# A change to a kernel

A Trainium2 kernel in Tile for eight cores. Each change is traced through the code before it is run; then its result is given, and at the end why.

## The inputs

From the reference program:

~~~python
kernel_name = 'mk_conv_seq_d2_conv_nhwc64_3f072b'
~~~

The reference program's inputs, by name, type and shape, before any split over the cores:

~~~text
x: bfloat16 [2, 256, 64, 64]
L0_conv_w_theta: bfloat16 [128, 256]
L0_conv_b_theta: bfloat16 [128]
L0_conv_w_phi: bfloat16 [128, 256]
L0_conv_b_phi: bfloat16 [128]
L0_conv_w_g: bfloat16 [128, 256]
L0_conv_b_g: bfloat16 [128]
L0_conv_w_out: bfloat16 [256, 128]
L0_conv_b_out: bfloat16 [256]
L1_conv_norm1_g: bfloat16 [256]
L1_conv_norm1_b: bfloat16 [256]
L1_conv_qkv_w: bfloat16 [768, 256]
L1_conv_qkv_b: bfloat16 [768]
L1_conv_rpb_table: bfloat16 [225, 8]
L1_conv_proj_w: bfloat16 [256, 256]
L1_conv_proj_b: bfloat16 [256]
L1_conv_gaze_w: bfloat16 [9, 9, 1, 256]
L1_conv_gaze_b: bfloat16 [256]
L1_conv_norm2_g: bfloat16 [256]
L1_conv_norm2_b: bfloat16 [256]
L1_conv_fc1_w: bfloat16 [1024, 256]
L1_conv_fc1_b: bfloat16 [1024]
L1_conv_fc2_w: bfloat16 [256, 1024]
L1_conv_fc2_b: bfloat16 [256]
~~~

## The kernel

This version passes the check below.

~~~python
import numpy as np
import ml_dtypes
import concourse.bass as bass
from concourse import mybir
from concourse.kernels.custom_comms.mesh import tile_mesh_allgather_device, tile_mesh_alltoall_device
BF = mybir.dt.bfloat16
F32 = mybir.dt.float32
ALU = mybir.AluOpType
AF = mybir.ActivationFunctionType
AX = mybir.AxisListType
GROUPS = [list(range(8))]
UNIT = 904
RATE = 430
SWITCH = 107
LAG = 200
LO, HI = 1e-30, 1e30
def input_shard_spec():
    return {"L1_conv_gaze_w": (None, None, None, ("core_a", "core_b", "hbm"))}
def _perm_tables():
    ident = np.eye(128, dtype=np.float32)
    J = np.zeros((128, 128), np.float32)
    for par in range(2):
        for x in range(64):
            nx, wx = divmod(x, 8)
            J[par * 64 + 63 - (wx * 8 + nx), par * 64 + x] = 1
    return np.stack([ident, J], axis=1).astype(ml_dtypes.bfloat16)
def kernel(tc, ins, outs):
    nc = tc.nc
    with nc.allow_non_contiguous_dma("layout loads"), nc.allow_low_precision("bf16 compute"):
        _Kernel(tc, ins, outs).run()
class _Kernel:
    def __init__(self, tc, ins, outs):
        self.tc, self.nc, self.ins, self.out = tc, tc.nc, ins, outs[0]
    def run(self):
        tc = self.tc
        from contextlib import ExitStack
        with ExitStack() as st:
            P = lambda **k: st.enter_context(tc.tile_pool(**k))
            self.c1 = P(name="c1", bufs=1)
            self.w2 = P(name="w2", bufs=2)
            self.w4 = P(name="w4", bufs=4)
            self.dr = P(name="dr", bufs=1, space=bass.MemoryType.DRAM)
            self.ps = P(name="ps", bufs=2, space=bass.MemoryType.PSUM)
            self.pa = P(name="pa", bufs=1, space=bass.MemoryType.PSUM)
            self.rr = 0
            self.only = None
            self.first = []
            self.tail = False
            self.chains = []
            self.credit = 0.0
            self.now = 0.0
            self.clk = {}
            self.banks = [0.0, 0.0]
            self.used = 0
            self.kv = [[], []]
            self.kvt = [None, None]
            self.a0 = [None, None]
            self.L = [dict(b=0), dict(b=1)]
            PE, ACT, DVE = mybir.EngineType.PE, mybir.EngineType.Activation, mybir.EngineType.DVE
            self.setup_a()
            self.theta(0)
            for _ in self.proj_chunk(0):
                pass
            with tc.manual_schedule(engines={PE, ACT, DVE}):
                self.body()
    def body(self):
        parts = [(0, 0, 4), (0, 4, 2), (0, 6, 2), (1, 0, 4), (1, 4, 2), (1, 6, 2)]
        ev = {k[:2]: dict(done=False, t=0.0) for k in parts}
        pj = self.chain(self.proj_gen())
        sc = self.chain(self.setup_c(), pj)
        po = self.chain(self.proj_own(), pj)
        th = self.chain(self.theta_gen(1), po)
        s00 = self.chain(self.stage1(0, 0, 4), ev[0, 0], sc)
        k00 = self.chain(self.keys_queries(0, 0, 4), s00)
        sd = self.chain(self.setup_d(), sc, th)
        s04 = self.chain(self.stage1(0, 4, 2), ev[0, 4], sc)
        k04 = self.chain(self.keys_queries(0, 4, 2), s04)
        s06 = self.chain(self.stage1(0, 6, 2, send=0), ev[0, 6], sc, s04)
        k06 = self.chain(self.keys_queries(0, 6, 2), s06)
        self.sent = [dict(done=False, t=0.0) for b in range(2)]
        c0 = self.chain(self.conv(0), self.sent[0])
        a0 = self.chain(self.attn(0), k00, k04, k06)
        p0 = [self.chain(self.proj(0, q), a0, c0, pri=1) for q in range(2)]
        s10 = self.chain(self.stage1(1, 0, 4), ev[1, 0], s06, pri=1)
        s14 = self.chain(self.stage1(1, 4, 2), ev[1, 4], s10, pri=0)
        k10 = self.chain(self.keys_queries(1, 0, 4), s10, a0, pri=2)
        s16 = self.chain(self.stage1(1, 6, 2, send=0), ev[1, 6], s10, pri=0)
        k14 = self.chain(self.keys_queries(1, 4, 2), s14, a0, pri=3)
        m0 = [self.chain(self.mlp_h(0, q), ev[1, 6], p0[q], pri=1) for q in range(2)]
        self.first, self.gelus = [s14, *p0, *m0], [*p0, *m0]
        k16 = self.chain(self.keys_queries(1, 6, 2), s16, pri=2)
        a1 = self.chain(self.attn(1), k10, k14, k16, *m0, pri=2)
        c1 = self.chain(self.conv(1), self.sent[1], c0, pri=1)
        for q in range(2):
            self.chain(self.mlp_o(0, q), m0[q], pri=5)
        for q in range(2):
            p = self.chain(self.proj(1, q), a1, c1, pri=0)
            h = self.chain(self.mlp_h(1, q), p, pri=1)
            self.chain(self.mlp_o(1, q), h, pri=2 * q)
        self.stream(parts, ev, {1: [pj], 3: [po, sc, th]})
        self.tail = True
        self.drain()
    def chain(self, gen, *after, pri=0):
        c = dict(gen=gen, after=after, done=False, t=0.0, ready=0.0, last=None, pri=pri, hold=False)
        self.chains.append(c)
        return c
    def able(self, c):
        return all(d["done"] for d in c["after"])
    def start_time(self, c):
        return max([c["ready"]] + [d["t"] for d in c["after"]])
    def advance(self, c, now):
        self.used = 0
        try:
            cost = c["gen"].send(c["last"])
        except StopIteration:
            c["done"] = True
            self.chains.remove(c)
            return 0
        t = now
        tb = None
        for k, v in cost.items():
            if k == "lat":
                t += v
            elif k in ("until", "hold"):
                pass
            elif k == "bg":
                self.clk["pool"] = max(self.clk.get("pool", 0), t) + v
            else:
                if k == "pe" and self.tail:
                    v *= 1.2
                t = max(self.clk.get(k, 0), t) + v
                self.clk[k] = t
                if k != "pe" and tb is None:
                    tb = t
        c["hold"] = cost.get("hold", False)
        for _ in range(self.used):
            self.banks.pop(0)
            self.banks.append(tb or t)
        c["t"] = c["last"] = t
        c["ready"] = cost.get("until", t + LAG)
        return cost.get("pe", 0)
    def step(self, rate):
        self.now += UNIT
        self.credit = min(self.credit + rate, 700.0)
        first = True
        while self.credit > 0:
            for c in self.chains:
                if (self.able(c) and self.start_time(c) <= self.now and self.banks[0] <= self.now + 200
                        and self.clk.get("dve", 0) <= self.now + 1200):
                    break
            else:
                return
            if first:
                self.credit -= SWITCH
            first = False
            self.credit -= self.advance(c, self.now)
    def drain(self, only=None):
        while self.chains:
            cs = [c for c in self.chains if self.able(c) and (only is None or c in only)]
            if not cs:
                break
            t = max(min(self.start_time(c) for c in cs), self.clk.get("pe", 0))
            c = min((c for c in cs if self.start_time(c) <= t), key=lambda c: c["pri"])
            self.keep_warm(self.start_time(c))
            self.advance(c, self.start_time(c))
    def keep_warm(self, until):
        n = int((until - self.clk.get("pe", 0) - 150) / 60)
        if not self.tail or n < 4:
            return
        p = self.ps.tile([128, 512], F32, tag="ox", name="warm")
        for _ in range(min(n, 60)):
            self.nc.tensor.matmul(p[:, 0:128], self.ident, self.ident, start=True, stop=True)
        self.clk["pe"] = until
    def bank(self, dtype=F32):
        if self.only is not None:
            return self.only
        n = 512 if dtype == F32 else 1024
        self.used += 1
        if not self.tail:
            return self.ps.tile([128, n], dtype, tag="ox", name="ox")
        self.rr += 1
        which = self.rr % 3
        if which == 0:
            return self.ps.tile([128, n], dtype, tag="ox", name="ox")
        if which == 1:
            return self.pa.tile([128, n], dtype, tag="acc%d" % (self.rr // 3 % 2), name="oxa")
        return self.ps.tile([128, n], dtype, tag="S", name="oxs")
    def transposes(self, blocks, evac):
        nc = self.nc
        t = self.bank(BF)
        for i, a in enumerate(blocks):
            nc.tensor.transpose(t[:, i * 128:(i + 1) * 128], a, self.ident)
        evac(t[:, :len(blocks) * 128])
    def setup_a(self):
        nc, ins, c1 = self.nc, self.ins, self.c1
        tab = nc.inline_tensor(_perm_tables(), name="permtab")
        pt = c1.tile([128, 2, 128], BF, name="permt")
        nc.scalar.dma_start(out=pt[:], in_=tab[:, :, :])
        self.ident, self.J = pt[:, 0, :], pt[:, 1, :]
        wn = {}
        for nm in ("theta", "phi", "g"):
            wn[nm] = c1.tile([128, 256], BF, name="wn_" + nm)
            nc.scalar.dma_start(out=wn[nm][:], in_=ins["L0_conv_w_" + nm][:, :])
        self.bbc = {}
        for nm in ("theta", "phi"):
            t = c1.tile([128, 128], BF, name="bbc_" + nm)
            nc.scalar.dma_start(out=t[:], in_=ins["L0_conv_b_" + nm][:].partition_broadcast(128))
            self.bbc[nm] = t
        t = c1.tile([128, 1], BF, name="bg")
        nc.scalar.dma_start(out=t[:], in_=ins["L0_conv_b_g"][:].unsqueeze(1))
        self.load_x()
        self.load_w()
        self.setup_b()
        self.mhalf = c1.tile([128, 4], F32, name="mhalf")
        nc.vector.memset(self.mhalf[:], -0.5)
        self.wT = {}
        for nm in ("theta", "phi", "g"):
            wt = c1.tile([128, 2, 128], BF, name="wt_" + nm)
            self.transposes([wn[nm][:, k * 128:(k + 1) * 128] for k in range(2)],
                            lambda p, wt=wt: nc.vector.tensor_copy(wt[:].rearrange("p a b -> p (a b)"), p))
            self.wT[nm] = wt
        self.bg = c1.tile([128, 1], F32, name="bg32")
        nc.vector.tensor_copy(self.bg[:], t[:])
    def load_x(self):
        nc = self.nc
        pid = nc.sync.partition_id()
        xs = self.ins["x"].rearrange("b (k p) h w -> b p k h w", p=128)
        xt = [self.c1.tile([128, 2, 8, 64], BF, name="xo%d" % b) for b in range(2)]
        for k in range(2):
            nc.sync.dma_start(out=xt[0][:, k], in_=xs[0][:, k, bass.ds(pid * 8, 8), :])
        self.xo = [t[:].rearrange("p k h w -> p k (h w)") for t in xt]
        self.xk = []
        xk = self.c1.tile([128, 8, 2, 512], BF, tag="big", name="xk")
        for q in range(8):
            t = xk[:, q]
            nc.sync.dma_start(out=t, in_=xs[0][:, :, q * 8:(q + 1) * 8, :].rearrange("p k h w -> p k (h w)"))
            self.xk.append(t)
        for k in range(2):
            nc.sync.dma_start(out=xt[1][:, k], in_=xs[1][:, k, bass.ds(pid * 8, 8), :])
    def theta(self, b):
        for _ in self.theta_gen(b):
            pass
    def theta_gen(self, b):
        nc = self.nc
        if b == 0:
            self.thT = []
        thT = self.c1.tile([128, 8, 128], BF, name="thT%d" % b)
        self.thT.append(thT)
        xo = self.xo[b]
        for half in range(2):
            p = self.bank()
            for h in range(4):
                for k in range(2):
                    r = half * 4 + h
                    for d in range(2):
                        nc.tensor.matmul(p[d * 64:d * 64 + 64, h * 128:(h + 1) * 128], xo[:, k, r * 64:(r + 1) * 64],
                                         self.wT["theta"][:, k, :], start=(k == 0), stop=(k == 1))
            nc.vector.tensor_tensor(thT[:, half * 4:half * 4 + 4], p[:].rearrange("p (a c) -> p a c", a=4),
                                    self.bbc["theta"][:].unsqueeze(1).to_broadcast([128, 4, 128]), ALU.add)
            yield dict(pe=430, dve=600)
    def keys_values(self, x, ph, g):
        nc = self.nc
        p = self.bank()
        for i in range(4):
            for k in range(2):
                nc.tensor.matmul(p[:, i * 128:(i + 1) * 128], x[:, k, i * 128:(i + 1) * 128],
                                 self.wT["phi"][:, k, :], start=(k == 0), stop=(k == 1))
        nc.vector.tensor_tensor(ph, p[:].rearrange("p (a c) -> p a c", a=4),
                                self.bbc["phi"][:].unsqueeze(1).to_broadcast([128, 4, 128]), ALU.add)
        yield dict(pe=430, dve=600, until=0)
        p = self.bank()
        for k in range(2):
            nc.tensor.matmul(p[:], self.wT["g"][:, k, :], x[:, k, :], start=(k == 0), stop=(k == 1))
        nc.vector.memset(g[:, :, 64:65], 1.0)
        nc.vector.tensor_scalar(g[:, :, 0:64], p[:].rearrange("p (a c) -> p a c", a=8), self.bg[:], None, ALU.add)
        yield dict(pe=430, dve=680, until=0)
    def proj_chunk(self, q):
        if q == 0:
            self.kv0 = self.c1.tile([128, 8, 1032], BF, tag="kv0", name="kv0")
            self.kvt[0] = self.kv0
        kv = self.kv0[:, q]
        ph = kv[:, 0:512].rearrange("p (a c) -> p a c", a=4)
        g = kv[:, 512:1032].rearrange("p (a c) -> p a c", a=8)
        self.kv[0].append((ph, g))
        yield from self.keys_values(self.xk[q], ph, g)
    def proj_gen(self):
        for q in range(1, 8):
            yield from self.proj_chunk(q)
    def proj_own(self):
        own = self.c1.tile([128, 1032], BF, name="kvown")
        yield from self.keys_values(self.xo[1], own[:, 0:512].rearrange("p (a c) -> p a c", a=4),
                                   own[:, 512:1032].rearrange("p (a c) -> p a c", a=8))
        ev = self.c1.tile([128, 8, 1032], BF, tag="big", name="kvall")
        self.kvt[1] = ev
        tile_mesh_allgather_device(self.tc, ev[:], own[:], "R p f -> S p R f", replica_groups=GROUPS)
        for q in range(8):
            self.kv[1].append((ev[:, q, 0:512].rearrange("p (a c) -> p a c", a=4),
                               ev[:, q, 512:1032].rearrange("p (a c) -> p a c", a=8)))
    def stream(self, parts, ev, need):
        nc = self.nc
        units = [(p, u) for p in parts for u in range(32 * p[2] // 4)]
        pend = []
        acc = {}
        def av(p, u, P):
            b, r0, nr = p
            npr = 4 // nr
            if u == 0:
                acc[p] = [self.pa.tile([128, nr, 65], F32, tag="acc%d" % r, name="acc") for r in range(2)]
            for pr in range(npr):
                for j in range(2):
                    h = (u * npr + pr) * 2 + j
                    g = self.kv[b][h // 8][1]
                    for nt in range(nr):
                        for r in range(2):
                            nc.tensor.matmul(acc[p][r][:, nt, :], P[r * 64:(r + 1) * 64, j, (pr * nr + nt) * 128:(pr * nr + nt + 1) * 128],
                                             g[r * 64:(r + 1) * 64, h % 8, :], start=(h == 0 and nt == 0),
                                             stop=(h == 63 and nt == nr - 1), skip_group_check=True)
            if u == 8 * nr - 1:
                self.finish_part(p, acc.pop(p), ev[p[:2]])
        for n, (p, u) in enumerate(units):
            b, r0, nr = p
            npr = 4 // nr
            if u == 0:
                if need.get(parts.index(p)):
                    self.drain(need[parts.index(p)])
                if r0 == 0:
                    self.a0[b] = self.c1.tile([128, 8, 65], F32, name="a0_%d" % b)
                    self.L[b]["oT"] = self.c1.tile([128, 8, 64], BF, name="oT%d" % b)
            rate = 300 if n < 32 else RATE
            S = self.ps.tile([128, 2, 512], F32, tag="S", name="S")
            for pr in range(npr):
                for r in range(2):
                    h = (u * npr + pr) * 2 + r
                    ph = self.kv[b][h // 8][0]
                    nc.tensor.matmul(S[:, r, pr * nr * 128:(pr + 1) * nr * 128], ph[r * 64:(r + 1) * 64, (h % 8) // 2, :],
                                     self.thT[b][r * 64:(r + 1) * 64, r0:r0 + nr].rearrange("p a c -> p (a c)"), start=True, stop=True)
            P = self.w4.tile([128, 2, 512], BF, name="P")
            nc.scalar.activation(P[:].rearrange("p a c -> p (a c)"), S[:].rearrange("p a c -> p (a c)"), AF.Exp)
            pend.append((p, u, P))
            if len(pend) > 2:
                av(*pend.pop(0))
            if not any(q == 8 * o[2] - 1 for o, q, _ in pend[:2]) or n == len(units) - 1:
                self.step(rate)
            else:
                self.now += UNIT
                self.credit += rate
        for it in pend:
            av(*it)
    def finish_part(self, p, acc, event):
        nc = self.nc
        b, r0, nr = p
        rs = slice(r0, r0 + nr)
        a0 = self.a0[b]
        nc.vector.tensor_copy(a0[:, rs], acc[0][:])
        nc.vector.tensor_tensor(a0[:, rs], a0[:, rs], acc[1][:], ALU.add)
        self.normalise(b, rs)
        if r0 == 0:
            self.ok = self.c1.tile([128, 2, 8], BF, tag="ok", name="ok")
        nc.vector.tensor_scalar(self.ok[:, 0, rs], a0[:, rs, 64], LO, None, ALU.is_ge)
        nc.vector.tensor_scalar(self.ok[:, 1, rs], a0[:, rs, 64], HI, None, ALU.is_le)
        event["done"] = True
        event["t"] = self.clk["dve"] = max(self.clk.get("dve", 0), self.now) + 1200
    def normalise(self, b, rs):
        nc = self.nc
        rl = self.w2.tile([128, 8, 1], F32, name="rl")
        nc.vector.reciprocal(rl[:, rs], self.a0[b][:, rs, 64:65])
        nc.vector.tensor_tensor(self.L[b]["oT"][:, rs, :], self.a0[b][:, rs, 0:64],
                                rl[:, rs].to_broadcast([128, rs.stop - rs.start, 64]), ALU.mult)
    def count(self):
        nc = self.nc
        t = self.bank()
        nc.tensor.matmul(t[0:1, 0:16], self.onec[:], self.ok[:].rearrange("p a c -> p (a c)"), start=True, stop=True)
        self.flag = self.c1.tile([1, 1], mybir.dt.int32, tag="flag", name="flag")
        cnt = self.w2.tile([1, 1], F32, name="cnt")
        nc.vector.tensor_reduce(cnt[:], t[0:1, 0:16], AX.X, ALU.add)
        nc.vector.tensor_copy(self.flag[:], cnt[:])
    def guard(self, b):
        tc, nc, c1 = self.tc, self.nc, self.c1
        kv = self.kvt[b]
        for c in list(self.chains):
            while c["hold"] and not c["done"]:
                self.advance(c, self.now)
        val = nc.values_load(self.flag[0:1, 0:1], min_val=0, max_val=2048)
        with tc.If(val < 2048):
            w = self.ps.tile([128, 512], F32, tag="ox", name="gw")
            thr = c1.tile([128, 128], BF, tag="gthr", name="thr")
            m = c1.tile([128, 1], F32, tag="gm", name="m")
            mt = c1.tile([128, 1], F32, tag="gmt", name="mt")
            mb = c1.tile([128, 1], BF, tag="gmb", name="mb")
            mr = c1.tile([1, 128], BF, tag="gmr", name="mr")
            s = c1.tile([128, 65], F32, tag="gs65", name="s65")
            P = c1.tile([128, 512], BF, tag="gP", name="gP")
            kc = c1.tile([128, 1032], BF, tag="gkc", name="kc")
            chunk = lambda q: nc.vector.tensor_copy(kc[:], kv[:, bass.ds(q, 1), :].rearrange("p a c -> p (a c)"))
            with tc.For_i(0, 8) as i:
                nc.vector.tensor_copy(thr[:], self.thT[b][:, bass.ds(i, 1), :].rearrange("p a c -> p (a c)"))
                nc.vector.memset(m[:], -3.0e38)
                nc.vector.memset(s[:], 0.0)
                with tc.For_i(0, 8) as q:
                    chunk(q)
                    for r in range(2):
                        h = slice(r * 64, (r + 1) * 64)
                        nc.tensor.matmul(w[:], thr[h, :], kc[h, 0:512], start=True, stop=True)
                        nc.vector.tensor_reduce(mt[:], w[:], AX.X, ALU.max)
                        nc.vector.tensor_tensor(m[:], m[:], mt[:], ALU.max)
                nc.vector.tensor_scalar(mb[:], m[:], -1.0, None, ALU.mult)
                nc.tensor.matmul(w[0:1, 0:128], mb[:], self.ident, start=True, stop=True)
                nc.vector.tensor_copy(mr[:], w[0:1, 0:128])
                with tc.For_i(0, 8) as q:
                    chunk(q)
                    for r in range(2):
                        h = slice(r * 64, (r + 1) * 64)
                        for a in range(4):
                            o = w[:, a * 128:(a + 1) * 128]
                            nc.tensor.matmul(o, kc[h, a * 128:(a + 1) * 128], thr[h, :], start=(a == 0), stop=False, skip_group_check=True)
                            nc.tensor.matmul(o, self.ones[:], mr[:], start=False, stop=True, skip_group_check=True)
                        nc.scalar.activation(P[:], w[:], AF.Exp)
                        for a in range(4):
                            g = 512 + (2 * a + r) * 65
                            nc.tensor.matmul(w[:, 0:65], P[:, a * 128:(a + 1) * 128], kc[:, g:g + 65], start=(a == 0), stop=(a == 3))
                        nc.vector.tensor_tensor(s[:], s[:], w[:, 0:65], ALU.add)
                nc.vector.tensor_copy(self.a0[b][:, bass.ds(i, 1), :].rearrange("p a c -> p (a c)"), s[:])
            self.normalise(b, slice(0, 8))
            self.only = w
            for r0 in (0, 4):
                for _ in self.stage1(b, r0, 4):
                    pass
            for r0, nr in self.L[b].get("kq", ()):
                for _ in self.keys_queries(b, r0, nr):
                    pass
            self.only = None
    def col(self, name, n):
        t = self.c1.tile([128, n], BF, name="cb_" + name)
        self.nc.sync.dma_start(out=t[:], in_=self.ins[name][:].rearrange("(k p) -> p k", p=128))
        return t
    def bcast(self, name, off, n):
        t = self.c1.tile([128, n], BF, name="bc_" + name)
        self.nc.sync.dma_start(out=t[:], in_=self.ins[name][off:off + n].partition_broadcast(128))
        return t
    def setup_b(self):
        nc, ins, c1 = self.nc, self.ins, self.c1
        dma = nc.sync.dma_start
        self.kbd = [c1.tile([128, 2, 8, 4, 64], BF, name="kbd%d" % b) for b in range(2)]
        self.hmask = c1.tile([128, 4], F32, name="hmask")
        nc.vector.memset(self.hmask[:], 0.0)
        for hh in range(4):
            nc.vector.memset(self.hmask[hh * 32:hh * 32 + 32, hh:hh + 1], 1.0)
        self.kbm = c1.tile([128, 2, 4], F32, name="kbm")
        self.vbd = c1.tile([128, 8, 4, 64], BF, name="vbd")
        nc.gpsimd.memset(self.vbd[:], 0.0)
        self.img = c1.tile([128, 72, 32], BF, name="img")
        nc.gpsimd.memset(self.img[:], 0.0)
        wz = c1.tile([32, 10, 128], BF, name="wz")
        nc.gpsimd.memset(wz[:], 0.0)
        gw = ins["L1_conv_gaze_w"]
        for dy in range(9):
            dma(out=wz[:, dy, 59:68], in_=gw[dy, :, 0, :].rearrange("w c -> c w"))
        wd = self.dr.tile([32, 10, 128], BF, name="wd")
        dma(out=wd[:], in_=wz[:])
        self.TW = c1.tile([128, 160, 64], BF, name="TW")
        wda = wd[:]
        for a in range(2):
            src = bass.AP(wda.tensor, wda.offset + a * 128, [[1, 64], [256, 160], [1, 64]])
            dma(out=self.TW[a * 64:(a + 1) * 64], in_=src)
        tb = c1.tile([8, 225], BF, name="tb")
        dma(out=tb[:], in_=ins["L1_conv_rpb_table"].rearrange("i h -> h i"))
        td = self.dr.tile([8, 225], BF, name="td")
        dma(out=td[:], in_=tb[:])
        bm = c1.tile([128, 8, 64], BF, name="bm")
        tda = td[:]
        te = self.dr.tile([8, 120, 8], BF, name="te")
        dma(out=te[:], in_=bass.AP(tda.tensor, tda.offset, [[1, 8], [15, 120], [1, 8]]))
        tea = te[:]
        for wp in range(2):
            for ny in range(8):
                src = bass.AP(tea.tensor, tea.offset + ny * 8, [[960, 8], [120, 8], [1, 64]])
                dma(out=bm[wp * 64 + ny * 8: wp * 64 + ny * 8 + 8], in_=src)
        self.biasT = c1.tile([128, 8, 64], BF, name="biasT")
        nc.gpsimd.tensor_copy(self.biasT[:], bm[:, :, ::-1])
    def load_w(self):
        nc, ins, c1 = self.nc, self.ins, self.c1
        dma = nc.sync.dma_start
        self.wo = c1.tile([128, 2, 128], BF, tag="hT0", name="wo_n")
        dma(out=self.wo[:], in_=ins["L0_conv_w_out"].rearrange("(k p) c -> p k c", p=128))
        self.qn = c1.tile([128, 6, 256], BF, tag="PT", name="qkv_n")
        dma(out=self.qn[:], in_=ins["L1_conv_qkv_w"].rearrange("(k p) c -> p k c", p=128))
        self.pn = c1.tile([128, 2, 256], BF, tag="x2b0", name="proj_n")
        dma(out=self.pn[:], in_=ins["L1_conv_proj_w"].rearrange("(k p) c -> p k c", p=128))
        self.f1 = c1.tile([128, 8, 256], BF, tag="x1_1", name="fc1_n")
        dma(out=self.f1[:], in_=ins["L1_conv_fc1_w"].rearrange("(k p) c -> p k c", p=128))
        self.f2 = c1.tile([128, 2, 1024], BF, tag="vs1", name="fc2_n")
        dma(out=self.f2[:], in_=ins["L1_conv_fc2_w"].rearrange("(k p) c -> p k c", p=128))
        self.bo = self.bcast("L0_conv_b_out", 0, 256)
        self.pb = c1.tile([1, 256], BF, name="pb")
        dma(out=self.pb[:], in_=ins["L1_conv_proj_b"][:].unsqueeze(0))
        self.onec = c1.tile([128, 1], BF, name="onec")
        nc.vector.memset(self.onec[:], 1.0)
        self.ones = c1.tile([1, 128], BF, name="ones")
        nc.vector.memset(self.ones[:], 1.0)
        self.vb = self.bcast("L1_conv_qkv_b", 512, 256)
        self.cols = {n: self.col(n, k) for n, k in (("L1_conv_norm1_g", 2), ("L1_conv_norm1_b", 2), ("L1_conv_norm2_g", 2),
                                                    ("L1_conv_norm2_b", 2), ("L1_conv_qkv_b", 6), ("L1_conv_gaze_b", 2),
                                                    ("L1_conv_fc1_b", 8), ("L1_conv_fc2_b", 2))}
    def setup_c(self):
        nc, c1 = self.nc, self.c1
        tr = lambda n: dict(pe=54 * n, dve=60 + 65 * n)
        self.woT = c1.tile([128, 256], BF, name="woT")
        self.transposes([self.wo[:, k, :] for k in range(2)], lambda p: nc.vector.tensor_copy(self.woT[:], p))
        yield tr(2)
        self.qkvT = c1.tile([128, 2, 768], BF, name="qkvT")
        for k in range(2):
            self.transposes([self.qn[:, o, k * 128:(k + 1) * 128] for o in range(6)],
                            lambda p, k=k: nc.vector.tensor_copy(self.qkvT[:, k, :], p))
            yield tr(6)
        f = {}
        for n, t in self.cols.items():
            f[n] = c1.tile(list(t.shape), F32, name="cf_" + n)
            nc.vector.tensor_copy(f[n][:], t[:])
        self.g1, self.b1, self.g2, self.b2 = (f["L1_conv_norm%d_%s" % (i, c)] for i in (1, 2) for c in "gb")
        self.qkvb = f["L1_conv_qkv_b"]
        for ch in range(2):
            nc.vector.tensor_scalar(self.kbm[:, ch], self.hmask[:], self.qkvb[:, 2 + ch:3 + ch], None, ALU.mult)
        self.ab = c1.tile([128, 2], F32, name="ab")
        nc.vector.tensor_tensor(self.ab[:], f["L1_conv_gaze_b"][:], self.qkvb[:, 4:6], ALU.add)
        self.f1b, self.f2b = f["L1_conv_fc1_b"], f["L1_conv_fc2_b"]
        yield dict(dve=800)
    def setup_d(self):
        nc, c1 = self.nc, self.c1
        tr = lambda n: dict(pe=54 * n, dve=60 + 65 * n)
        self.projT = c1.tile([128, 2, 256], BF, name="projT")
        self.projTp = c1.tile([128, 2, 256], BF, name="projTp")
        for k in range(2):
            self.transposes([self.pn[:, o, k * 128:(k + 1) * 128] for o in range(2)],
                            lambda p, k=k: nc.vector.tensor_copy(self.projT[:, k, :], p))
            yield tr(2)
            self.transposes([self.pn[:, o, k::2] for o in range(2)],
                            lambda p, k=k: nc.vector.tensor_copy(self.projTp[:, k, :], p))
            yield tr(2)
        self.fc1T = c1.tile([128, 2, 1024], BF, name="fc1T")
        for k in range(2):
            self.transposes([self.f1[:, o, k * 128:(k + 1) * 128] for o in range(8)],
                            lambda p, k=k: nc.vector.tensor_copy(self.fc1T[:, k, :], p))
            yield tr(8)
        self.fc2T = c1.tile([128, 8, 256], BF, name="fc2T")
        for o in range(2):
            self.transposes([self.f2[:, o, k * 128:(k + 1) * 128] for k in range(8)],
                            lambda p, o=o: nc.vector.tensor_copy(self.fc2T[:, :, o * 128:(o + 1) * 128],
                                                                 p.rearrange("p (k c) -> p k c", k=8)))
            yield tr(8)
    def rstd(self, mv, n):
        nc = self.nc
        rs = self.w4.tile([128, 2], F32, name="rs")
        ve = self.w4.tile([128, 2], F32, name="ve")
        nc.vector.tensor_scalar(ve[:, 0:n], mv[:, 0:n, 1], 1e-5, None, ALU.add)
        nc.gpsimd.tensor_tensor(rs[:, 0:n], ve[:, 0:n], self.mhalf[:, 0:n], ALU.pow)
        return rs
    def ln_stats(self, xin):
        nc = self.nc
        n = xin.shape[1]
        st = self.w4.tile([128, 2, 6], F32, name="st")
        mv = self.w4.tile([128, 2, 2], F32, name="mv")
        for t in range(n):
            nc.vector.bn_stats(st[:, t, :], xin[:, t, :])
        for t in range(n):
            nc.vector.bn_aggr(mv[:, t, :], st[:, t, :])
        return mv, self.rstd(mv, n)
    def ln_apply(self, xin, mv, rs):
        nc = self.nc
        n = xin.shape[1]
        xn = self.w4.tile([128, 2, 256], BF, name="xn")
        for t in range(n):
            nc.vector.tensor_scalar(xn[:, t, :], xin[:, t, :], mv[:, t, 0:1], rs[:, t:t + 1], ALU.subtract, ALU.mult)
        return xn
    def channels_psum(self, xn, n):
        nc = self.nc
        p = self.bank(BF)
        for k in range(2):
            for t in range(n):
                o, i = p[:, (k * n + t) * 128:(k * n + t + 1) * 128], xn[:, t, k * 128:(k + 1) * 128]
                if self.only is None:
                    nc.tensor.transpose(o, i, self.ident)
                else:
                    nc.tensor.matmul(o, i, self.ident, start=True, stop=True)
        return p
    def l1_alloc(self, b):
        c1, L = self.c1, self.L[b]
        L["x1"] = c1.tile([128, 4, 256], F32, tag="x1_%d" % b, name="x1")
        L["xT"] = c1.tile([128, 2, 8, 64], BF, name="xT_%d" % b)
        L["xW"] = c1.tile([128, 2, 8, 8, 8], BF, name="xW_%d" % b)
        L["qT"] = c1.tile([128, 2, 8, 8, 8], BF, name="qT_%d" % b)
        L["vs"] = [(0, c1.tile([128, 8, 8, 32], BF, tag="vs%d" % b, name="vs"))]
        L["vr"] = {}
    def stage1(self, b, r0, nr, send=None):
        nc, L = self.nc, self.L[b]
        if "xT" not in L:
            self.l1_alloc(b)
        xo, oT, xT, xW, qT = self.xo[b], L["oT"][:].rearrange("p a c -> p (a c)"), L["xT"], L["xW"], L["qT"]
        t0, n = r0 // 2, nr // 2
        rows = slice(r0, r0 + nr)
        p = self.bank()
        for i in range(n):
            sl = slice((t0 + i) * 128, (t0 + i + 1) * 128)
            nc.tensor.matmul(p[:, i * 256:(i + 1) * 256], oT[:, sl], self.woT[:], start=True, stop=False, skip_group_check=True)
            for k in range(2):
                nc.tensor.matmul(p[:, i * 256 + k * 128:i * 256 + (k + 1) * 128], xo[:, k, sl], self.ident,
                                 start=False, stop=(k == 1), skip_group_check=True)
        x1 = L["x1"][:, t0:t0 + n]
        nc.vector.tensor_tensor(x1, p[:, 0:n * 256].rearrange("p (a c) -> p a c", a=n),
                                self.bo[:].unsqueeze(1).to_broadcast([128, n, 256]), ALU.add)
        mv, rs = self.ln_stats(x1)
        if send is not None and self.only is None:
            self.count()
        yield dict(pe=214 * n, dve=170 + 640 * n, pool=500)
        xn = self.ln_apply(x1, mv, rs)
        yield dict(dve=330 * n)
        p = self.channels_psum(xn, n)
        for k in range(2):
            nc.vector.tensor_scalar(xT[:, k, rows].rearrange("p r (w n) -> p r n w", w=8),
                                    p[:, k * n * 128:(k + 1) * n * 128].rearrange("p (r n w) -> p r n w", r=nr, n=8),
                                    self.g1[:, k:k + 1], self.b1[:, k:k + 1], ALU.mult, ALU.add)
        yield dict(pe=108 * n, dve=120 + 270 * n)
        for rp in range(r0, r0 + nr, 2):
            p = self.bank()
            for i in range(2):
                for k in range(2):
                    for d in range(2):
                        nc.tensor.matmul(p[d * 64:d * 64 + 64, i * 256:(i + 1) * 256], xT[:, k, rp + i, :],
                                         self.qkvT[:, k, 512:768], start=(k == 0), stop=(k == 1))
            off, vs = [v for v in L["vs"] if v[0] <= rp][-1]
            nc.vector.tensor_tensor(vs[:, :, rp - off:rp - off + 2, :].rearrange("p j r c -> p r j c"),
                                    p[:].rearrange("p (r j c) -> p r j c", r=2, j=8),
                                    self.vb[:].rearrange("p (j c) -> p j c", j=8).unsqueeze(1).to_broadcast([128, 2, 8, 32]), ALU.add)
            if rp == r0:
                for k in range(2):
                    nc.gpsimd.tensor_copy(xW[:, k, :, rows, :].rearrange("p n r w -> p r w n"),
                                          xT[:, k, rows].rearrange("p r (w n) -> p r w n", w=8))
            yield dict(pe=430, dve=600, bg=1130 * n if rp == r0 else 0, until=0)
        if self.only is None:
            L["rows"] = L.get("rows", 0) + nr
        if send is not None:
            for c in self.first if b else ():
                while not c["done"] if c in self.gelus else L["rows"] < 8:
                    self.advance(c, self.start_time(c))
            self.guard(b)
            self.exchange_v(b, 0)
            self.sent[b].update(done=True, t=max(self.clk["dve"], self.now))
    def keys_queries(self, b, r0, nr):
        nc, L = self.nc, self.L[b]
        xT, qT = L["xT"], L["qT"]
        rows = slice(r0, r0 + nr)
        if self.only is None:
            L.setdefault("kq", []).append((r0, nr))
        c = nr * 64
        for ch in range(2):
            p = self.bank()
            for k in range(2):
                nc.tensor.matmul(p[:, 0:c], self.qkvT[:, k, 256 + ch * 128:256 + (ch + 1) * 128], xT[:, k, rows].rearrange("p r x -> p (r x)"),
                                 start=(k == 0), stop=(k == 1))
            pv = p[:, 0:c].rearrange("p (r w n) -> p r w n", r=nr, w=8)
            kb = self.kbd[b][:, ch].rearrange("p n h (r w) -> p h r w n", r=8)
            for hh in range(4):
                if self.tail and hh % 2:
                    nc.scalar.activation(kb[:, hh, rows], pv, AF.Identity, scale=self.hmask[:, hh:hh + 1], bias=self.kbm[:, ch, hh:hh + 1])
                else:
                    nc.vector.tensor_scalar(kb[:, hh, rows], pv, self.qkvb[:, 2 + ch:3 + ch], self.hmask[:, hh:hh + 1], ALU.add, ALU.mult)
            yield dict(pe=c, dve=240 + 4 * c if not self.tail else 120 + 2 * c, until=0)
            p = self.bank()
            for k in range(2):
                nc.tensor.matmul(p[:, 0:c], self.qkvT[:, k, ch * 128:(ch + 1) * 128], xT[:, k, rows].rearrange("p r x -> p (r x)"),
                                 start=(k == 0), stop=(k == 1))
            nc.vector.tensor_scalar(qT[:, ch, :, rows, :].rearrange("p n r w -> p r w n"),
                                    p[:, 0:c].rearrange("p (r w n) -> p r w n", r=nr, w=8),
                                    self.qkvb[:, ch:ch + 1], 4.0, ALU.add, ALU.mult)
            yield dict(pe=c, dve=60 + c, until=0)
    def exchange_v(self, b, i):
        L = self.L[b]
        off, vs = L["vs"][i]
        nr = vs.shape[2]
        vr = self.c1.tile([128, 8, nr * 32], BF, tag="vr%d" % i, name="vr")
        tile_mesh_alltoall_device(self.tc, vr[:], vs[:].rearrange("p j r c -> p j (r c)"), replica_groups=GROUPS, stream="v")
        L["vr"][i] = (off, nr, vr)
    def image(self, b, i):
        nc = self.nc
        off, nr, vr = self.L[b]["vr"][i]
        v = vr[:].rearrange("p y (r c) -> p r y c", r=nr)
        f0 = 4 + off * 8
        for h in range(2):
            o = self.img[h * 64:h * 64 + 64, f0 - h:f0 - h + nr * 8, :].rearrange("p (r y) c -> p r y c", r=nr)
            (nc.gpsimd if self.tail and h else nc.vector).tensor_copy(o, v[h * 64:h * 64 + 64])
    def conv(self, b):
        nc, c1, L = self.nc, self.c1, self.L[b]
        gs = c1.tile([128, 8, 16, 8], BF, name="gs")
        yield dict(lat=2300 if self.tail else 3500)
        for i in range(len(L["vs"])):
            self.image(b, i)
        yield dict(dve=600, lat=1000) if self.tail else dict(dve=1200)
        for q in range(2):
            p = self.bank()
            for cp in range(8):
                for d in range(5):
                    for par in range(2):
                        c = (q * 8 + cp) * 2 + par
                        nc.tensor.matmul(p[par * 64:par * 64 + 64, cp * 64:(cp + 1) * 64], self.TW[:, c * 5 + d, :],
                                         self.img[:, 2 * d:2 * d + 64, c], start=(d == 0), stop=(d == 4), skip_group_check=True)
                if cp in (1, 3, 5):
                    yield dict(pe=540, until=0, hold=True)
            nc.vector.tensor_copy(gs[:, :, q * 8:q * 8 + 8, :].rearrange("p y c r -> p c r y"),
                                  p[:].rearrange("p (c r y) -> p c r y", c=8, r=8))
            yield dict(pe=540, dve=600)
        gr = c1.tile([128, 8, 128], BF, name="gr")
        tile_mesh_alltoall_device(self.tc, gr[:], gs[:].rearrange("p y c r -> p y (c r)"), replica_groups=GROUPS, stream="g")
        yield dict(lat=3500)
        gzT = c1.tile([128, 2, 8, 64], BF, name="gzT")
        L["gzT"] = gzT
        grv = gr[:].rearrange("p j (c r) -> p r (j c)", r=8)
        p = self.bank(BF)
        for r in range(8):
            nc.tensor.transpose(p[:, r * 128:(r + 1) * 128], grv[:, r, :], self.J)
        nc.vector.tensor_copy(gzT[:].rearrange("p a r x -> p r a x"), p[:].rearrange("p (r a x) -> p r a x", r=8, a=2))
        yield dict(pe=432, dve=1100)
    def attn_v(self, b, wp):
        nc, xW = self.nc, self.L[b]["xW"]
        p = self.bank()
        for i in range(2):
            w = wp * 2 + i
            for k in range(2):
                for d in range(2):
                    nc.tensor.matmul(p[d * 64:d * 64 + 64, i * 256:(i + 1) * 256], xW[:, k, w].rearrange("p r x -> p (r x)"),
                                     self.qkvT[:, k, 512:768], start=(k == 0), stop=(k == 1))
        for par in range(2):
            s = slice(par * 64, par * 64 + 64)
            o = self.vbd[s, wp * 2:wp * 2 + 2, :, par * 32:par * 32 + 32]
            i = p[s].rearrange("p (w h a d) -> p w h a d", w=2, h=4, a=2)[:, :, :, par, :]
            if self.tail:
                nc.scalar.activation(o, i, AF.Identity)
            else:
                nc.vector.tensor_copy(o, i)
    def attn_s(self, b, wp):
        nc, qT = self.nc, self.L[b]["qT"][:].rearrange("p c n r w -> p c (n r w)")
        p = self.bank()
        nc.tensor.matmul(p[:], self.ident, self.biasT[:].rearrange("p h m -> p (h m)"), start=True, stop=False, skip_group_check=True)
        for i in range(2):
            w = wp * 2 + i
            for ch in range(2):
                nc.tensor.matmul(p[i * 64:(i + 1) * 64, ch * 256:(ch + 1) * 256], qT[:, ch, w * 64:(w + 1) * 64],
                                 self.kbd[b][:, ch, w].rearrange("p h m -> p (h m)"), start=False, stop=True, skip_group_check=True)
        p3 = p[:].rearrange("p (h m) -> p h m", h=8)
        mx = self.w4.tile([128, 8, 1], F32, name="mx")
        nc.vector.tensor_reduce(mx[:], p3, AX.X, ALU.max)
        sb = self.w2.tile([128, 8, 64], F32, name="sb")
        nc.vector.tensor_tensor(sb[:], p3, mx[:].to_broadcast([128, 8, 64]), ALU.subtract)
        return sb
    def attn_e(self, sb):
        nc = self.nc
        pe = self.w2.tile([128, 8, 64], BF, name="pe")
        self.last_exp = nc.scalar.activation(pe[:], sb[:], AF.Exp)
        return pe
    def attn_n(self, pe):
        nc = self.nc
        l = self.w4.tile([128, 8, 1], F32, name="l")
        nc.vector.tensor_reduce(l[:], pe[:], AX.X, ALU.add)
        rl = self.w4.tile([128, 8, 1], F32, name="rlw")
        nc.vector.reciprocal(rl[:], l[:])
        pn = self.w4.tile([128, 8, 64], BF, name="pn")
        nc.gpsimd.tensor_tensor(pn[:], pe[:], rl[:].to_broadcast([128, 8, 64]), ALU.mult)
        return pn
    def attn_t(self, PT, pns, wp):
        nc = self.nc
        pt = self.bank(BF)
        for j in range(2):
            for hp in range(4):
                o = j * 512 + hp * 128
                nc.tensor.transpose(pt[:, o:o + 128], pns[wp + j][:, hp * 2:hp * 2 + 2, :].rearrange("p h m -> p (h m)"), self.ident)
        o = PT[:, wp:wp + 2].rearrange("p a h n -> p (a h n)")
        if self.tail:
            nc.scalar.activation(o, pt[:], AF.Identity)
        else:
            nc.vector.tensor_copy(o, pt[:])
    def attn(self, b):
        nc, c1, L = self.nc, self.c1, self.L[b]
        PT = c1.tile([128, 4, 4, 128], BF, name="PT")
        sb, pe, pn, ts, te, tn = {}, {}, {}, {}, {}, {}
        for i in range(6):
            if i < 4:
                sb[i] = self.attn_s(b, i)
                ts[i] = yield dict(pe=430, dve=1200, until=ts.get(i - 1, 0))
            if 0 <= i - 1 < 4:
                pe[i - 1] = self.attn_e(sb[i - 1])
                te[i - 1] = yield dict(act=480, until=0)
            if i < 4:
                self.attn_v(b, i)
                yield dict(pe=430, **{"act" if self.tail else "dve": 800}, until=te.get(i - 2, 0))
            else:
                yield dict(until=te[i - 2])
            if 0 <= i - 2 < 4:
                pn[i - 2] = self.attn_n(pe[i - 2])
                tn[i - 2] = yield dict(dve=700, pool=1100, until=tn.get(1, 0) if i == 4 else ts.get(i, 0))
            if i == 4:
                self.attn_t(PT, pn, 0)
                yield dict(pe=432, **{"act" if self.tail else "dve": 1100}, until=te[3])
        yield dict(until=tn[3])
        self.attn_t(PT, pn, 2)
        yield dict(pe=432, **{"act" if self.tail else "dve": 1100})
        aT = c1.tile([128, 2, 512], BF, name="aT")
        L["aT"] = aT
        for ch in range(2):
            p = self.bank()
            for w in range(8):
                for e in range(2):
                    hp = ch * 2 + e
                    o = p[e * 64:e * 64 + 64, :].rearrange("p (y n x) -> p n y x", y=8, n=8)[:, w]
                    nc.tensor.matmul(o, self.vbd[:, w, hp, :], PT[:, w // 2, hp, (w % 2) * 64:(w % 2) * 64 + 64],
                                     start=(w == 0), stop=(w == 7), skip_group_check=True)
            if self.tail and ch:
                nc.scalar.activation(aT[:, ch, :], p[:], AF.Identity, bias=self.ab[:, ch:ch + 1])
            else:
                nc.vector.tensor_scalar(aT[:, ch, :], p[:], self.ab[:, ch:ch + 1], None, ALU.add)
            yield dict(pe=216, **{"act" if self.tail else "dve": 600}, until=0)
        yield {}
    def proj(self, b, tp):
        nc, L = self.nc, self.L[b]
        if "hT" not in L:
            L["hT"] = self.c1.tile([128, 2, 512], BF, name="hT%d" % b)
            L["x2b"] = self.c1.tile([128, 4, 256], BF, name="x2b%d" % b)
        hT, x2b = L["hT"], L["x2b"]
        p = self.bank()
        for i in range(2):
            t = tp * 2 + i
            o = p[:, i * 256:(i + 1) * 256]
            for k in range(2):
                nc.tensor.matmul(o, L["aT"][:, k, t * 128:(t + 1) * 128], self.projT[:, k, :], start=(k == 0), stop=False)
            nc.tensor.matmul(o, self.ones[:], self.pb[:], start=False, stop=False)
            for k in range(2):
                nc.tensor.matmul(o, L["gzT"][:, k, 2 * t:2 * t + 2, :].rearrange("p r x -> p (r x)"), self.projTp[:, k, :], start=False, stop=(k == 1))
            if i == 0:
                yield dict(pe=535, until=0, hold=True)
        x2 = self.w2.tile([128, 2, 256], F32, name="x2")
        nc.vector.tensor_tensor(x2[:], p[:].rearrange("p (a c) -> p a c", a=2), L["x1"][:, tp * 2:tp * 2 + 2, :], ALU.add)
        mv, rs = self.ln_stats(x2[:])
        nc.gpsimd.tensor_copy(x2b[:, tp * 2:tp * 2 + 2], x2[:])
        yield dict(pe=535, dve=1450, pool=600)
        hn = self.ln_apply(x2[:], mv, rs)
        yield dict(dve=660)
        p = self.channels_psum(hn, 2)
        for k in range(2):
            nc.vector.tensor_scalar(hT[:, k, tp * 256:(tp + 1) * 256], p[:, k * 256:(k + 1) * 256], self.g2[:, k:k + 1], self.b2[:, k:k + 1],
                                    ALU.mult, ALU.add)
        yield dict(pe=216, dve=660)
    def mlp_h(self, b, tp):
        nc, c1, L = self.nc, self.c1, self.L[b]
        sl = slice(tp * 256, (tp + 1) * 256)
        if not hasattr(self, "G"):
            self.G = c1.tile([128, 2, 2, 8, 256], BF, tag="kv0", name="G")
        G = self.G[:, b, tp]
        for o in range(0, 8, 2):
            p = self.bank()
            for e in range(2):
                for k in range(2):
                    nc.tensor.matmul(p[:, e * 256:(e + 1) * 256], self.fc1T[:, k, (o + e) * 128:(o + e + 1) * 128], L["hT"][:, k, sl],
                                     start=(k == 0), stop=(k == 1))
            for e in range(2):
                nc.scalar.activation(G[:, o + e, :], p[:, e * 256:(e + 1) * 256], AF.Gelu, bias=self.f1b[:, o + e:o + e + 1])
            yield dict(pe=430, act=720, until=0)
    def mlp_o(self, b, tp):
        nc, c1, L = self.nc, self.c1, self.L[b]
        G = self.G[:, b, tp]
        y = c1.tile([128, 2, 256], BF, tag="y%d" % tp, name="y")
        for ch in range(2):
            p = self.bank()
            for t in range(2):
                nc.tensor.matmul(p[:, t * 128:(t + 1) * 128], L["x2b"][:, tp * 2 + t, ch * 128:(ch + 1) * 128], self.ident,
                                 start=(t == 0), stop=False, skip_group_check=True)
            for o in range(8):
                nc.tensor.matmul(p[:, 0:256], self.fc2T[:, o, ch * 128:(ch + 1) * 128], G[:, o, :],
                                 start=False, stop=(o == 7), skip_group_check=True)
                if o == 3:
                    yield dict(pe=535, until=0, hold=True)
            nc.vector.tensor_scalar(y[:, ch, :], p[:, 0:256], self.f2b[:, ch:ch + 1], None, ALU.add)
            if "ev" not in L:
                L["ev"] = c1.tile([128, 2, 2, 8, 256], BF, tag="big", name="ev")
            ev = L["ev"][:, tp, ch]
            tile_mesh_allgather_device(self.tc, ev, y[:, ch, :], "R p f -> S p R f", replica_groups=GROUPS, stream="y%d" % ch)
            dst = self.out[b, ch * 128:(ch + 1) * 128].rearrange("c (r t h) w -> c t r (h w)", t=2, h=4)[:, tp]
            nc.sync.dma_start(out=dst, in_=ev)
            yield dict(pe=430, dve=340, until=0)
~~~

## The check

Each version is built for the chip and then run in the instruction-level simulator with its race detector on. The run must end, and the outputs must be finite and agree with the reference within bounds. A version can fail by a data race, a semaphore race, a deadlock, NaN or inf, wrong values, a read of memory that it has not written, or a refusal by the build. The simulator fills memory that was never written with NaN and refuses most reads of bytes that still belong to an earlier tile. Tile gives a tile its slot at its first write; tiles of one tag take their slots in the order in which the code first writes them, while other ready work may be reordered; a deadlock over slots is found when the kernel is built. The race detector takes semaphore waits and drains, with what follows from them, as order. Queue order serves between TensorE's matmuls and transposes, except in the row-tile case below; on another engine it does not order a compute instruction's write after an earlier compute instruction's read, whatever the distance. It also counts as data races, when nothing orders them, two engines on one PSUM bank and 32-partition quadrant, reads included; two matmuls from different row tiles of one tiling mode into one bank and quadrant; and two Pool instructions in which different Q7 cores both read or both write the same 16 partitions, the cores being counted from each operand's start partition. A wait on an engine's compute instruction covers its earlier compute instructions. Most reads of SBUF or PSUM bytes last written under another tensor's name are refused, padding included.

## Change 1, to the kernel above

~~~diff
--- before.py
+++ after.py
@@ -79,20 +79,22 @@
         k06 = self.chain(self.keys_queries(0, 6, 2), s06)
         self.sent = [dict(done=False, t=0.0) for b in range(2)]
         c0 = self.chain(self.conv(0), self.sent[0])
-        a0 = self.chain(self.attn(0), k00, k04, k06)
+        v0 = self.chain(self.attn_values(0), s06)
+        a0 = self.chain(self.attn(0), k00, k04, k06, v0)
         p0 = [self.chain(self.proj(0, q), a0, c0, pri=1) for q in range(2)]
         s10 = self.chain(self.stage1(1, 0, 4), ev[1, 0], s06, pri=1)
         s14 = self.chain(self.stage1(1, 4, 2), ev[1, 4], s10, pri=0)
-        k10 = self.chain(self.keys_queries(1, 0, 4), s10, a0, pri=2)
+        k10 = self.chain(self.keys_queries(1, 0, 4), s10, pri=2)
         s16 = self.chain(self.stage1(1, 6, 2, send=0), ev[1, 6], s10, pri=0)
-        k14 = self.chain(self.keys_queries(1, 4, 2), s14, a0, pri=3)
+        k14 = self.chain(self.keys_queries(1, 4, 2), s14, pri=2)
         m0 = [self.chain(self.mlp_h(0, q), ev[1, 6], p0[q], pri=1) for q in range(2)]
         self.first, self.gelus = [s14, *p0, *m0], [*p0, *m0]
+        v1 = self.chain(self.attn_values(1), s16, a0, pri=2)
         k16 = self.chain(self.keys_queries(1, 6, 2), s16, pri=2)
-        a1 = self.chain(self.attn(1), k10, k14, k16, *m0, pri=2)
+        a1 = self.chain(self.attn(1), k10, k14, k16, v1, *m0, pri=2)
         c1 = self.chain(self.conv(1), self.sent[1], c0, pri=1)
         for q in range(2):
-            self.chain(self.mlp_o(0, q), m0[q], pri=5)
+            self.chain(self.mlp_o(0, q), m0[q], a1, c1, pri=5)
         for q in range(2):
             p = self.chain(self.proj(1, q), a1, c1, pri=0)
             h = self.chain(self.mlp_h(1, q), p, pri=1)
@@ -457,7 +459,7 @@
             dma(out=wz[:, dy, 59:68], in_=gw[dy, :, 0, :].rearrange("w c -> c w"))
         wd = self.dr.tile([32, 10, 128], BF, name="wd")
         dma(out=wd[:], in_=wz[:])
-        self.TW = c1.tile([128, 160, 64], BF, name="TW")
+        self.TW = c1.tile([128, 160, 64], BF, tag="TW", name="TW")
         wda = wd[:]
         for a in range(2):
             src = bass.AP(wda.tensor, wda.offset + a * 128, [[1, 64], [256, 160], [1, 64]])
@@ -776,6 +778,10 @@
             nc.scalar.activation(o, pt[:], AF.Identity)
         else:
             nc.vector.tensor_copy(o, pt[:])
+    def attn_values(self, b):
+        for i in range(4):
+            self.attn_v(b, i)
+            yield dict(pe=800, **{"act" if self.tail else "dve": 600}, until=0)
     def attn(self, b):
         nc, c1, L = self.nc, self.c1, self.L[b]
         PT = c1.tile([128, 4, 4, 128], BF, name="PT")
@@ -787,11 +793,7 @@
             if 0 <= i - 1 < 4:
                 pe[i - 1] = self.attn_e(sb[i - 1])
                 te[i - 1] = yield dict(act=480, until=0)
-            if i < 4:
-                self.attn_v(b, i)
-                yield dict(pe=430, **{"act" if self.tail else "dve": 800}, until=te.get(i - 2, 0))
-            else:
-                yield dict(until=te[i - 2])
+            yield dict(until=te.get(i - 2, 0))
             if 0 <= i - 2 < 4:
                 pn[i - 2] = self.attn_n(pe[i - 2])
                 tn[i - 2] = yield dict(dve=700, pool=1100, until=tn.get(1, 0) if i == 4 else ts.get(i, 0))
@@ -864,7 +866,7 @@
     def mlp_o(self, b, tp):
         nc, c1, L = self.nc, self.c1, self.L[b]
         G = self.G[:, b, tp]
-        y = c1.tile([128, 2, 256], BF, tag="y%d" % tp, name="y")
+        y = c1.tile([128, 2, 256], BF, tag="y%d%d" % (b, tp), name="y")
         for ch in range(2):
             p = self.bank()
             for t in range(2):
@@ -877,7 +879,7 @@
                     yield dict(pe=535, until=0, hold=True)
             nc.vector.tensor_scalar(y[:, ch, :], p[:, 0:256], self.f2b[:, ch:ch + 1], None, ALU.add)
             if "ev" not in L:
-                L["ev"] = c1.tile([128, 2, 2, 8, 256], BF, tag="big", name="ev")
+                L["ev"] = c1.tile([128, 2, 2, 8, 256], BF, tag="TW" if b else "big", name="ev")
             ev = L["ev"][:, tp, ch]
             tile_mesh_allgather_device(self.tc, ev, y[:, ch, :], "R p f -> S p R f", replica_groups=GROUPS, stream="y%d" % ch)
             dst = self.out[b, ch * 128:(ch + 1) * 128].rearrange("c (r t h) w -> c t r (h w)", t=2, h=4)[:, tp]
~~~

### Trace

1. Hunks in order.
 - `body`: new chains `v0`, `v1` (`attn_values`). `a0` and `a1` gain them as predecessors, `k10`/`k14` lose `a0`, and `mlp_o(0,q)` gains `a1, c1`. Touched: `vbd`, `kbd[1]`, `qT_1`, PSUM tags `ox`/`acc0`/`acc1`/`S`.
 - `setup_b`: `TW` gets the explicit tag "TW".
 - `attn_values`: four `attn_v` calls, one bank each.
 - `attn`: the `attn_v` calls leave the loop; a bare `yield dict(until=te.get(i - 2, 0))` remains.
 - `mlp_o`: the `y` tags go from two to four; `ev` of b=1 moves from "big" to "TW".

2. `v0` reads `xW` and writes `vbd`. `xW[:, k, :, rows, :]` is written by Pool inside `stage1` at `rp == r0`, for rows 0-3, 4-5 and 6-7. `v0` follows `s06`, which follows `s04`; `s00` is not named. `s00` becomes able after unit 33 and `s06` only after unit 65, and `step` takes the first able chain in list order, where `s00` is earlier. `s06` also ends in `exchange_v(b, 0)`, which needs `vs` rows of `s00`. The guard's re-run of `stage1` is emitted before `s06` ends, so `v0` follows that too. No unwritten read.

3. `vbd` is one tile for both batches. Does `v1` overwrite it before attention 0 has read it? `v1 = self.chain(self.attn_values(1), s16, a0, pri=2)`: its instructions are emitted after the last `self.vbd[:, w, hp, :]` matmul of `a0`, and Tile adds the write-after-read wait. The off-diagonal zeros come from the Pool memset and are never overwritten, since each copy fills only `par * 32:par * 32 + 32` of its own half. Closed.

4. `attn` timing: i=0,1 give `te.get` = 0; i=2 reads `te[0]`, i=4 `te[2]`, i=5 `te[3]`. `te[3]` is set at i=4 before i=5. `ts` still receives its value from the first yield of the trip. No KeyError.

5. `k10` and `k14` earlier: they write `kbd[1]` and `qT_1`, distinct from batch 0, and read `xT_1` rows of `s10` and `s14`. If they run before guard 1, `L.setdefault("kq", [])` records them and the guard repeats them. Between yields they hold no bank. Closed.

6. `s16` advances `p0` without testing `able`, so `a0` must be finished by the tail. After unit 65: `s06` lasts to about unit 73. `c0` (8 x 540), `v0` (4 x 800) and `k06` (512) total 8032, plus about 16 x 107 for switches, roughly 23 units at 430, reaching about unit 96. `a0` then needs about 3016 plus switches and latencies, ending near unit 112 of 127. In `drain`, `a0` has priority 0 and stands before `s16` in the list. `L["aT"]` exists when `p0` wants it, with moderate margin.

7. Space: are two more `y` tags, 2 x 1024 B, within the limit? Bytes per partition:
 - constants, `xo` and "big": 4192 + 4096 + 16512 = 24800
 - `thT`, `kv0`, `kvown`, `a0`, `oT`, small: 28960, giving 53760
 - guard tiles 4000; `kbd` and masks 16448: 74208
 - `vbd`, `img`, `wz`, `TW`: 31744, giving 105952
 - `tb`, `bm`, `biasT` 2528; `hT`, `PT`, `x2b`, `x1`, `vs`: 28672, giving 137152
 - biases and columns 2080; `woT`, `qkvT` 3584; `cf`, `ab` 288; `projT`, `projTp`, `fc1T`, `fc2T` 10240: 153344
 - `xT`, `xW`, `qT` 12288; `vr` 4096; `gs`, `gr`, `gzT` 6144; `aT` 2048: 177920
 - `y` 4096; `w2` 10368; `w4` 17408: 209792.

 The Trainium skill's SBUF page gives about 208 KiB usable. About 3 KB remains. Whether the collective helpers take SBUF is not in the printed lines. The sum fits.

8. `TW` holds 160 x 64 x 2 = 20480 B and `ev` 16384 B, so the slot does not grow. Is `TW` still read when `ev` of b=1 is first written? Its last readers are the `conv(1)` matmuls, and `mlp_o(1,q)` follows `h`, `p`, then `c1`. The new tile gets its slot at first write, after `TW` is released. The writes arrive from peers; the helper's ready handshake is not printed, but the tile reuse has the same form as `kvall` to `ev` in "big". `ev` of b=0 keeps "big", after `kvall` is released. With separate `ev` and `y` tags the two batches may interleave without waiting on each other's slots.

9. Delayed `mlp_o(0)`: it reads `G[:, 0]`, `x2b0` and `fc2T`. `G` has a separate b index, and `x2b0` has no later tile. Values stay intact.

10. Can a held bank deadlock? `mlp_o` yields at `o == 3` with its bank open, and `drain` picks by priority. Take X as the PE clock once `a1` and `c1` are done:
 - `p(1,0)` bank 1, PE to X+1284; `p(1,1)` bank 2, to X+2568, ready at X+3534 and X+4984.
 - `mlp_o(0,0)` ch0 is bank 3, resumed at once; ch1 is bank 4, likewise.
 - `mlp_o(0,1)` ch0 is bank 5; one `channels_psum` of `p(1,0)`, bank 6, intervenes; then it resumes.
 - ch1 is bank 7, PE near X+6943. Here `p(1,0)` completes, and `h(1,0)` (priority 1) then keeps the PE with `until=0`. It is followed by `o(1,0)`, `h(1,1)` and `o(1,1)`, all ahead of priority 5. About 13 banks are opened while bank 7 stays open.

11. What does bank 7 use? Tail calls rotate over `ox` (two slots), `acc0`/`acc1` (one each) and `S` (two). In `ox` or `S` the later tiles can use the other slot, as slots come from a free pool. In `acc`, the sixth call after would want the same single slot, and on the manually ordered PE that is a cycle. Tail calls before bank 1: `s16` 4, `m0` 8, `v1` 4, `k16` 4, `a1` 8, `c1` 3 = 31. With nothing left over from the stream, bank 1 has `rr` = 32 and bank 7 `rr` = 38; 38 % 3 = 2, tag `S`, which is safe. A leftover of 2 modulo 3 banks would hit `acc`.

12. Leftover: from unit 97, `a0`, `p0`, `s10`, `k10`, `s14`, `k14` and the last transpose total about 9812 plus switches, near 29 units of 430 against about 31. A leftover of zero or a few banks is plausible; a whole `k14` (4 banks) gives 42 % 3 = 0, tag `ox`, also safe. A partial one remains possible.

13. Weighing: the data flow closes. The riskiest new access is `ev` of b=1 over `TW`, closed by `p = self.chain(self.proj(1, q), a1, c1, pri=0)`. The remaining risks are the held bank of step 10, a build deadlock for some leftovers, and the thin space margin of step 7. Forecast: it passes, with a deadlock as the main alternative.

Verdict before the run: it passes the check (chance of passing: 62 in 100).

### Result

The version passed the check.

## Why change 1 passed

A near version deadlocked:

~~~text
concourse.bass_interp.DeadlockException: Deadlock detected!
Tile ev_5520 (needed by I-5541, InstRemoteDMABroadcastHostgenTriggerAnt from custom_comms/mesh.py::135) is waiting for a slot of tag 'big' of pool 'c1' (bufs=1); all of that tag's slots are held by ev_5382.
Tile y_5566 (needed by I-5578, InstTensorScalarPtr from kernel.py::880) is waiting for a slot of tag 'y1' of pool 'c1' (bufs=1); all of that tag's slots are held by y_5414.
If the tiles on a line above must be live at the same time, raise bufs= for their tag or give some of them another tag.
[cut]
~~~

From that version to this one:

~~~diff
--- before.py
+++ after.py
@@ -460,5 +460,5 @@
         wd = self.dr.tile([32, 10, 128], BF, name="wd")
         dma(out=wd[:], in_=wz[:])
-        self.TW = c1.tile([128, 160, 64], BF, name="TW")
+        self.TW = c1.tile([128, 160, 64], BF, tag="TW", name="TW")
         wda = wd[:]
         for a in range(2):
@@ -867,5 +867,5 @@
         nc, c1, L = self.nc, self.c1, self.L[b]
         G = self.G[:, b, tp]
-        y = c1.tile([128, 2, 256], BF, tag="y%d" % tp, name="y")
+        y = c1.tile([128, 2, 256], BF, tag="y%d%d" % (b, tp), name="y")
         for ch in range(2):
             p = self.bank()
@@ -880,5 +880,5 @@
             nc.vector.tensor_scalar(y[:, ch, :], p[:, 0:256], self.f2b[:, ch:ch + 1], None, ALU.add)
             if "ev" not in L:
-                L["ev"] = c1.tile([128, 2, 2, 8, 256], BF, tag="big", name="ev")
+                L["ev"] = c1.tile([128, 2, 2, 8, 256], BF, tag="TW" if b else "big", name="ev")
             ev = L["ev"][:, tp, ch]
             tile_mesh_allgather_device(self.tc, ev, y[:, ch, :], "R p f -> S p R f", replica_groups=GROUPS, stream="y%d" % ch)
~~~

The fragile place is the output stage. `self.chain(self.mlp_o(0, q), m0[q], a1, c1, pri=5)` now holds batch 0's output back until batch 1's attention and convolution are done, so in `drain` it competes by priority with `proj(1, q)`, `mlp_h(1, q)` and `mlp_o(1, q)`, which have priorities 0 to 2. Parts of `mlp_o` of both batches can therefore be emitted interleaved.

The near version has `tag="y%d" % tp` and `ev` always in "big", each with one slot. Its message names both: a new `ev` waits for "big", held by `ev_5382`, and `y_5566` waits for 'y1', held by `y_5414`. Likely a batch 1 `mlp_o` was emitted while a batch 0 one still had accesses to come. The waiting instructions then likely stand ahead of ones that the holders still need, so the slots are never freed; the full order is not printed.

`tag="y%d%d" % (b, tp)` and `tag="TW" if b else "big"` give each batch its own slots. `ev` of b=1 waits only for `TW`, whose last readers are the matmuls of `conv(1)`; `mlp_o(1, q)` follows `proj(1, q)`, which names `c1`. The rule, from the message: tiles live together need separate slots.

On a chip. No chip run of this version is shown, and a pass in the simulator leaves that open.

The trace in hindsight. The forecast was right. Step 8 decided it: separate `ev` and `y` tags let the batches interleave, and `TW` is free by then.

The sum of step 7 fits on a recount.

Step 10 is false at its end, where `o(1,0)`, `h(1,1)` and `o(1,1)` are "all ahead of priority 5". `drain` compares priorities only among chains whose start time has come. By the step's own clock `o(1,0)` runs before the last step of `h(1,1)`, and `o(1,1)` may start only when that step's Gelus end, 720 or more after the PE clock. So `mlp_o(0,1)` resumes before `o(1,1)`, and about 11 banks, not 13, are opened while bank 7 is held. The risk of step 11 stays, since it needs only six.

Steps 11 and 12 rest on a guessed leftover of PSUM calls, step 7 on unprinted helper space, step 8 on an unprinted handshake. The pass settles the PSUM-bank deadlock and the space for this build.

To carry over. When a chain is delayed so that two batches' output stages can interleave in a manually ordered schedule, check every single-slot tag they share, and that a reused slot's last reader is a predecessor of its new writer.
